# A change to a kernel

A Trainium2 kernel in raw Bass. Each change is traced through the code before it is run; then its result is given, and at the end why.

## The inputs

The reference program's inputs, by name, type and shape:

~~~text
x: float32 [2, 1024, 256]
ctx_512: float32 [2, 77, 128]
g_xattn: float32 [2]
g_ffn: float32 [2]
L0_xattn_Wq: float32 [256, 256]
L0_xattn_bq: float32 [256]
L0_xattn_Wk: float32 [128, 256]
L0_xattn_bk: float32 [256]
L0_xattn_Wv: float32 [128, 256]
L0_xattn_bv: float32 [256]
L0_ffn_w1: float32 [256, 1024]
L0_ffn_b1: float32 [1024]
L0_ffn_w2: float32 [1024, 256]
L0_ffn_b2: float32 [256]
L1_xattn_Wq: float32 [256, 256]
L1_xattn_bq: float32 [256]
L1_xattn_Wk: float32 [128, 256]
L1_xattn_bk: float32 [256]
L1_xattn_Wv: float32 [128, 256]
L1_xattn_bv: float32 [256]
L1_xattn_Wo: float32 [256, 256]
L1_xattn_bo: float32 [256]
L1_ffn_wg: float32 [256, 8]
L1_ffn_w1: float32 [8, 256, 1024]
L1_ffn_b1: float32 [8, 1024]
L1_ffn_w2: float32 [8, 1024, 256]
L1_ffn_b2: float32 [8, 256]
~~~

## The kernel

This version passes the check below. Parts that the changes do not touch are left out, as marked.

~~~python
from contextlib import ExitStack
import concourse.bass as bass
from concourse import mybir
F32 = mybir.dt.float32
F32R = mybir.dt.float32r
BF16 = mybir.dt.bfloat16
I32 = mybir.dt.int32
U32 = mybir.dt.uint32
ALU = mybir.AluOpType
ACT = mybir.ActivationFunctionType
AX_X = mybir.AxisListType.X
P = 128
# ... lines 13 to 19 left out
ROUNDS = ([(0, c) for c in range(4)] + [(1, c) for c in range(4)]
          + [(2, 0), (2, 1), (2, 2), (3, 0), (2, 3), (3, 1), (3, 2), (3, 3), (3, 4)])
PIECES = [(0, 4), (4, 4), (8, 4), (12, 2), (14, 2)]
# ... lines 23 to 26 left out
def flamingo_gated_two_layers(nc, x, ctx_512, g_xattn, g_ffn,
                              Wq0, bq0, Wk0, bk0, Wv0, bv0, w1_0, b1_0, w2_0, b2_0,
                              Wq1, bq1, Wk1, bk1, Wv1, bv1, Wo1, bo1, wg, w1, b1, w2, b2, out):
    B, S, D = x.shape
# ... lines 31 to 35 left out
    NC = NT // 4
    KD = D // P
    PAIRS = FF // (2 * P)
# ... lines 39 to 45 left out
    NB_PAIRS = NC * PAIRS
    RING = 2 * PAIRS
    BLOCKS = [(0, 0, 2), (0, 2, 2)] + [(e, 0, 4) for e in range(1, NE - 1)] + [(NE - 1, 0, 2), (NE - 1, 2, 2)]
# ... lines 49 to 57 left out
    with ExitStack() as ctx:
        def sb(name, shape, dt=F32):
            return ctx.enter_context(nc.sbuf_tensor(name, shape, dt))
        def sem(name):
            return ctx.enter_context(nc.semaphore(name))
        xr = sb("residual", [P, NT, D])
        w_hi = sb("w_hi", [P, RING, 2, 2, 256], F32R)
        w_lo = sb("w_lo", [P, RING, 2, 2, 256], F32R)
        w_raw = sb("w_raw", [P, 2, 2, 2, 256])
        xn = sb("xn", [P, 2, 4, D])
        xT_hi = sb("xT_hi", [P, 2, KD, 512], F32R)
        xT_lo = sb("xT_lo", [P, 2, KD, 512], F32R)
# ... lines 70 to 103 left out
        PS = ctx.enter_context(nc.psum_tensor("PS", [P, 8, 512], F32))
# ... lines 105 to 200 left out
        gate_bf = spare[:, 1568:1616].bitcast(BF16).rearrange("p (a k t) -> p a k t", a=3, k=2)
        b2e_bc = kv[:, 0:NE * D].rearrange("p (e d) -> p e d", e=NE)
        tg_unit = small[:, 19:20]
        b2_hl, ones_b2 = w_lo[0:33, 7, 0, 0, :], w_lo[0:33, 7, 0, 1, 0:P]
        b2_raw = b2_bc[0:33, :]
        ones_hl, bq_pad = w_hi[0:33, 7, 0, 0, 0:P], w_hi[0:33, 7, 0, 1, 0:2 * KP]
        bq_pad = bq_pad.rearrange("p (b k) -> p b k", b=2)
        bq_hl = bq_pad[:, :, 0:KEYS]
        pick_row = w_hi[:, 5, :, :, :].rearrange("p a b c -> p (a b c)").rearrange("p (r n) -> p r n", n=P)
        minus_ident = w_hi[:, 6, 1, 0, 0:P]
        bias_hl, bias_hi = w_hi[:, 6, 0, 0, 0:P], w_hi[:, 6, 0, 1, 0:P]
        gD = view(0, 2, 2, 512)
        yD = view(2048, 2, 4, D)
        tD = view(4096, 4, D)
        T = PS[:, 0:2, :]
        H = PS[:, 2:6, :].rearrange("p (s f) n -> p s f n", s=2)
        O = PS[:, 6:8, :].rearrange("p b (t d) -> p (b t) d", d=D)
        SA_pad = [PS[:, 2 + 2 * i, 0:4 * KP].rearrange("p (t n) -> p t n", t=4) for i in range(2)]
        SA = [s[:, :, 0:KEYS] for s in SA_pad]
        ATA = [PS[:, 3 + 2 * i, :] for i in range(2)]
        SC = PS[:, 2:5, :]
        AT0, AT1, PV = PS[:, 5, :], PS[:, 6, :], PS[:, 7, 0:2 * (P + HH)]
        O_last = PS[:, 1:2, 0:D]
        def turned_bank(r):
            if r in (NR - 2, NR - 1):
                return PS[:, 4 + r - NR, :].rearrange("p (k n) -> p k n", k=KD)
            return T
        def logit_columns_bank(c):
# ... lines 229 to 234 stand in the diff
            return [pair for pair in (i, 3 + i, 6 + i) if pair < HEADS // 2]
        x_loaded = [sem(f"x_loaded{c}") for c in range(NC)]
        ctx_loaded = sem("ctx_loaded")
        wq0_loaded = sem("wq0_loaded")
        b0_loaded = sem("b0_loaded")
        v0_loaded = sem("v0_loaded")
        v1_loaded = sem("v1_loaded")
        query_loaded = sem("query_loaded")
        setup_loaded = sem("setup_loaded")
        late_loaded = sem("late_loaded")
        raw_loaded = [sem(f"raw_loaded{s}") for s in range(2)]
        consts_made = sem("consts_made")
        pool_chain = sem("pool_chain")
        dve_chain = sem("dve_chain")
        act_chain = sem("act_chain")
        setup_psum = sem("setup_psum")
        ctx_copied = sem("ctx_copied")
        wqT_copied = sem("wqT_copied")
        kt_copied = sem("kt_copied")
        kw_copied = sem("kw_copied")
        v0_copied = sem("v0_copied")
        v1_psum = sem("v1_psum")
        v1_copied = sem("v1_copied")
        v1_placed = sem("v1_placed")
        bq_ready = sem("bq_ready")
        ones_ready = sem("ones_ready")
        bias_copied = sem("bias_copied")
        par_ready = sem("par_ready")
        pick_ready = sem("pick_ready")
        vblk_zeroed = sem("vblk_zeroed")
        bo_psum = sem("bo_psum")
        bo_ready = sem("bo_ready")
        keys_placed = sem("keys_placed")
        late_split = sem("late_split")
        tanh_ready = sem("tanh_ready")
        w_hi_ready = sem("w_hi_ready")
        w_lo_ready = sem("w_lo_ready")
        var_ready = sem("var_ready")
        rstd_ready = sem("rstd_ready")
        xn_ready = sem("xn_ready")
        xn_saved = [sem(f"xn_saved{s}") for s in range(2)]
        tr_ready = sem("tr_ready")
# ... lines 277 to 282 stand in the diff
        a_exp = sem("a_exp")
        a_tr = sem("a_tr")
        a_trcopied = sem("a_trcopied")
        a_pv = sem("a_pv")
        x1_ready = sem("x1_ready")
        hid_ready = sem("hid_ready")
        shift_ready = sem("shift_ready")
        bias_split = sem("bias_split")
        knot_ready = sem("knot_ready")
        gelu_ready = sem("gelu_ready")
        rise_ready = sem("rise_ready")
        weighted = sem("weighted")
        grid_ready = sem("grid_ready")
        quant_ready = sem("quant_ready")
        hhi_ready = sem("hhi_ready")
        hlo_ready = sem("hlo_ready")
        hT_used = sem("hT_used")
        half_done = sem("half_done")
        o_free = sem("o_free")
        x2_ready = sem("x2_ready")
        q_ready = sem("q_ready")
        q_copied = sem("q_copied")
        c_scores = sem("c_scores")
        c_shift = sem("c_shift")
        c_exp = sem("c_exp")
        c_trA = sem("c_trA")
        c_trB = sem("c_trB")
        c_copA = sem("c_copA")
# ... lines 311 to 319 left out
        lgT_ready = sem("lgT_ready")
# ... lines 321 to 330 left out
        idx_ready = sem("idx_ready")
# ... lines 332 to 341 left out
        NR = len(ROUNDS)
        def tiles_of(r):
            if r >= NR:
                return INPUTS[min(r - NR, NE)][1:]
# ... lines 346 to 358 left out
        def round_used(eng, r):
            s, c = ROUNDS[r] if r < NR else (4, 0)
            if s == 0:
                eng.wait_ge(a_scores, c + 1)
            elif s == 1:
                eng.wait_ge(hid_ready, PAIRS * (c + 1))
            elif s == 2:
                eng.wait_ge(q_ready, c + 1)
            elif s == 3:
                eng.wait_ge(lgT_ready, c + 1)
            else:
                eng.wait_ge(hid_ready, NB_PAIRS + PAIRS * (r - NR + 1))
        def step_of(G):
            n, p = divmod(G, PAIRS)
            e, first, count = BLOCKS[n]
            r = NR + (n if e == 0 else e + 1)
            return e, p, first, count, r
# ... lines 376 to 384 left out
        def _(sp):
# ... lines 386 to 391 left out
            def rows(src):
# ... lines 393 to 403 left out
            later(bias_rows[B1_0 - 4:B1_0 + 4, :], rows(b1_0))
            later(bias_rows[B1 - 4:B1 - 4 + 8 * NE, :], b1.rearrange("e (r p) -> (e r) p", p=P))
            for at_row, src in ((BQ1, bq1), (BK1, bk1), (BV1, bv1)):
                later(bias_rows[at_row - 4:at_row - 2, :], rows(src))
            for row in (0, 32):
                later(b1_rows[row:row + 8, :], rows(b1_0))
# ... lines 410 to 438 left out
            def place_values(j, h):
                a, b = max(KEYS * h, P * j), min(KEYS * (h + 1), P * (j + 1))
                heads = slice(HD * h, HD * h + HD)
# ... lines 442 to 466 left out
        def _(pool):
# ... lines 468 to 500 left out
            def low_parts(u, a=0, b=2):
                if a == 0:
                    pool.wait_ge(w_hi_ready, u + 1)
                ins = pool.tensor_tensor(w_lo[:, u % RING, a:b, :, :].rearrange("p a b c -> p (a b c)"),
                                         w_raw[:, u % 2, a:b, :, :].rearrange("p a b c -> p (a b c)"),
                                         w_hi[:, u % RING, a:b, :, :].rearrange("p a b c -> p (a b c)").bitcast(F32),
                                         ALU.subtract)
# ... lines 508 to 514 left out
            pool.memset(Vblk[:, :, :, 0:P], 0.0).then_inc(vblk_zeroed, 1)
            power(2)
            for c in range(1, NC):
                pool.wait_ge(a_scores, c + 1)
                low_parts(c - 1, 0, 1)
                power(c + 2)
                low_parts(c - 1, 1, 2)
            low_parts(NC - 1, 0, 1)
            low_parts(NC - 1, 1, 2)
            power(NC + 2)
            power(NC + 3)
            power(2 * NC)
            pool.wait_ge(hT_used, NB_PAIRS)
            flag = dict(allow_small_or_imprecise_dtypes=True)
            pool.iota(iota_e, pattern=[[1, NE]], base=0, channel_multiplier=0, **flag).then_inc(rt_consts, 1)
            pool.iota(tile_of, pattern=[[0, 2], [1, NT]], base=0, channel_multiplier=0, **flag).then_inc(rt_consts, 1)
            pool.iota(places, pattern=[[1, P], [0, 2]], base=0, channel_multiplier=0, **flag).then_inc(rt_consts, 1)
            pool.iota(part1, pattern=[[1, 1]], base=1, channel_multiplier=1, **flag).then_inc(rt_consts, 1)
            link(pool.memset(notfirst, 1.0))
            pool.memset(notfirst[:, :, 0:1], 0.0).then_inc(rt_consts, 1)
            for c in range(NC):
                if c + 1 < NC:
                    power(round_of(2, c + 1))
                low_parts(PAIRS + 2 * c)
                if c >= 1:
                    power(round_of(3, c - 1))
                if c == NC - 1:
                    power(round_of(3, 3))
# ... lines 543 to 553 stand in the diff
                    pool.indirect_dma_start(xn[:, (NR + i) % 2, j, :], None, normed_rows,
                                            bass.IndirectOffsetOnAxis(ap=src_idx[:, a:a + 1].bitcast(U32), axis=0),
                                            bounds_check=TOK - 1, oob_is_err=False).then_inc(gathered[i % 2][j], 16)
            def scatter(e):
                if e == 0:
                    pool.wait_ge(out_init, 16 * len(PIECES))
                else:
                    pool.wait_ge(added, 64 * e)
                for j in range(4):
                    a = 4 * e + j
                    pool.wait_ge(y_ready, a + 1)
                    pool.indirect_dma_start(out_rows,
                                            bass.IndirectOffsetOnAxis(ap=dst_idx[:, a:a + 1].bitcast(U32), axis=0),
                                            yD[:, e % 2, j, :], None, bounds_check=TOK - 1, oob_is_err=False,
                                            compute_op=ALU.add).then_inc(added, 16)
            for i in range(3):
                gather(i)
            for e in range(NE):
                if e + 3 < len(INPUTS):
                    gather(e + 3)
                scatter(e)
            pool.wait_ge(added, 64 * NE)
        @block.scalar
        def _(act):
            def link(ins, n=[0]):
                n[0] += 1
                ins.then_inc(act_chain, 1)
                act.wait_ge(act_chain, n[0])
            def x_hi(r):
                act.wait_ge(tr_ready, r + 1)
                if r >= 2:
# ... lines 585 to 590 stand in the diff
            def x_copy(r):
                act.wait_ge(tr_ready, r + 1)
                if r >= 2:
                    round_used(act, r - 2)
                act.activation((xT_even, xT_odd)[r % 2], T, ACT.Copy).then_inc(xlo_ready, 1)
            def high_parts(u):
                act.wait_ge(raw_loaded[u % 2], 32 * (u // 2 + 1))
                if u == RING - 1:
                    act.wait_ge(a_scores, NC)
                if u >= RING:
                    v = u - RING
                    act.wait_ge(hT_used, NB_PAIRS if v < PAIRS else NB_PAIRS + v + 1)
                act.activation(w_hi[:, u % RING, :, :, :].rearrange("p a b c -> p (a b c)"),
                               w_raw[:, u % 2, :, :, :].rearrange("p a b c -> p (a b c)"),
                               ACT.Copy).then_inc(w_hi_ready, 1)
            act.dma_start(ctx_sb[0:KEYS, :, :], ctx_512.rearrange("b k d -> k b d")).then_inc(ctx_loaded, 16)
            act.dma_start(wk0_sb, Wk0).then_inc(ctx_loaded, 16)
            for at_row, src in ((BK0, bk0), (BQ0, bq0)):
                act.dma_start(bias_rows0[at_row:at_row + 2, :], src.rearrange("(r p) -> r p", p=P)).then_inc(b0_loaded, 16)
            act.wait_ge(setup_psum, 1)
            act.activation(ctxT, PS[:, 2, 0:2 * KEYS].rearrange("p (b k) -> p b k", b=2), ACT.Copy).then_inc(ctx_copied, 1)
            act.wait_ge(setup_psum, 2)
            act.activation(biasT[:, 0:4], PS[:, 4, 320:324], ACT.Copy).then_inc(ctx_copied, 1)
            act.wait_ge(ctx_copied, 2)
            for m in range(KD):
                ins = act.activation(KT0[:, m, :], PS[:, 4, m * 2 * KEYS:(m + 1) * 2 * KEYS], ACT.Identity,
                                     bias=biasT[:, BK0 + m:BK0 + m + 1])
            ins.then_inc(kt_copied, 1)
            act.wait_ge(setup_psum, 3)
            act.activation(wqT, PS[:, 3, :].rearrange("p (k d) -> p k d", k=KD), ACT.Copy).then_inc(wqT_copied, 1)
# ... lines 621 to 623 left out
            act.activation(bq_hl, PS[0:33, 5, 0:2 * KEYS].rearrange("p (b k) -> p b k", b=2), ACT.Copy).then_inc(kw_copied, 1)
            act.activation(KW, PS[:, 6, 0:KD * 2 * KEYS].rearrange("p (m b k) -> p m b k", m=KD, b=2),
                           ACT.Copy).then_inc(kw_copied, 1)
# ... lines 627 to 629 left out
            act.activation(V1[0:KEYS, :, :], PS[0:KEYS, 7, :].rearrange("p (b d) -> p b d", b=2),
                           ACT.Copy).then_inc(v1_copied, 1)
# ... lines 632 to 638 left out
            def first_values():
                act.wait_ge(setup_psum, 5)
                act.wait_ge(tanh_ready, 1)
                act.activation(V0[0:KEYS, :, :], PS[0:KEYS, 6, :].rearrange("p (b d) -> p b d", b=2), ACT.Copy,
                               scale=tg[0:KEYS, 0:1]).then_inc(v0_copied, 1)
            def second_keys():
                act.wait_ge(setup_psum, 6)
                act.activation(biasT[:, 4:NBR], PS[:, 5, 320:320 + NBR - 4], ACT.Copy).then_inc(bias_copied, 1)
                act.wait_ge(bias_copied, 1)
                act.wait_ge(par_ready, 1)
                for h in range(2):
                    ins = act.activation(parbk[:, h, :], biasT[:, BK1:BK1 + KD], ACT.Copy, scale=par[:, h:h + 1])
# ... lines 651 to 656 left out
            for c in range(NC):
# ... lines 658 to 660 left out
                else:
                    x_hi(NC)
# ... lines 663 to 665 left out
                act.activation(eAT[0:KEYS, :], ATA[c % 2][0:KEYS, :], ACT.Copy).then_inc(a_trcopied, 1)
# ... lines 667 to 669 left out
            def apply(r):
                act.wait_ge(shift_ready, 1 if r < 2 * NC else 2)
                act.wait_ge(tr_ready, r - 1)
# ... lines 673 to 679 left out
            def to_grid(g):
# ... lines 681 to 683 left out
                act.activation(aB[:, g % 2, :, :], H[:, g % 2, :, :], ACT.Identity,
                               bias=small[:, 18:19]).then_inc(grid_ready, 1)
            def ffn_output(c):
                act.wait_ge(hT_used, PAIRS * (c + 1))
                act.wait_ge(tr_ready, NC + c + 2)
                act.activation(xn[:, (c + 1) % 2, :, :].bitcast(I32), O, ACT.Copy, scale=256.0).then_inc(o_free, 1)
# ... lines 690 to 694 left out
            act.activation(minus_ident, ident[:, :], ACT.Copy, scale=-1.0).then_inc(minus_ready, 1)
            act.activation(small[:, 20:21], small[:, 16:17], ACT.Gelu)
            to_grid(0)
            for g in range(NB_PAIRS + 1):
                r = NC + g // PAIRS + 1
                if g < NB_PAIRS:
# ... lines 701 to 709 left out
                    if g == PAIRS - 1:
                        act.wait_ge(bo_psum, 1)
                        act.activation(bo_bc[:, :], T[:, 0, 0:D], ACT.Copy).then_inc(bo_ready, 1)
                if g == NB_PAIRS:
                    copy_queries(0)
                if g >= 1:
# ... lines 716 to 719 left out
                    act.activation(hT_hi[:, k % 4, :, :], hB[:, k % 2, :, :].bitcast(I32), ACT.Copy,
# ... lines 721 to 723 left out
                if g < NB_PAIRS:
                    if g % PAIRS == 0:
                        x_hi(r)
# ... lines 727 to 730 left out
            def copy_logits(c):
# ... lines 732 to 735 left out
                act.activation(lgT[0:NE, 0:n], logit_columns_bank(c)[:, 0:n], ACT.Copy).then_inc(lgT_copied, 1)
            for t in range(NT + 2):
                if 1 <= t <= NT:
# ... lines 739 to 742 left out
                    act.activation(eT[:, 0:4, :], AT0.rearrange("p (j n) -> p j n", j=4),
                                   ACT.Copy).then_inc(c_copA, 1)
                    act.wait_ge(c_trB, s + 1)
                    act.activation(eT[:, 4:8, :], AT1.rearrange("p (j n) -> p j n", j=4),
                                   ACT.Copy).then_inc(c_copB, 1)
                    act.wait_ge(c_trA, 2 * s + 2)
                    n = HK - (KJ - 1) * P
                    act.activation(eT[0:n, 8:10, :], AT0[0:n, 0:2 * P].rearrange("p (j n) -> p j n", j=2),
                                   ACT.Copy).then_inc(c_copA, 1)
                c = t // 4
                if t % 4 == 2 and c + 1 < NC:
                    x_hi(round_of(2, c + 1))
                if t % 4 == 3 and c + 1 < NC:
                    copy_queries(c + 1)
                if t in (8, 12, 16):
                    x_hi(round_of(3, TURN_AT[t]))
                if t in COLUMNS_AT:
                    copy_logits(COLUMNS_AT[t])
                if t >= 2:
                    s = t - 2
                    act.wait_ge(c_ctr, s + 1)
                    act.activation(concT[:, s % 2, :, :], AT1[:, 0:256].rearrange("p (k n) -> p k n", k=2),
                                   ACT.Copy).then_inc(c_ctcopied, 1)
                if t == NT:
                    x_hi(round_of(3, 3))
                if t < NT:
                    for i, heads in enumerate((slice(0, 12), slice(12, 16))):
                        act.wait_ge(c_shift, 2 * t + 1 + i)
                        act.activation(eC[:, t % 2, heads, :], eC[:, t % 2, heads, :], ACT.Exp, scale=HD ** -0.5
                                       ).then_inc(c_exp, 1)
                    if t == 0:
                        ffn_output(NC - 1)
                    if t == 1:
                        act.wait_ge(hT_used, NB_PAIRS)
                    if t % 2 == 1:
                        high_parts(PAIRS + t // 2)
            copy_logits(2)
            copy_logits(3)
            x_hi(round_of(3, 4))
            copy_logits(4)
            act.wait_ge(rt_in, 1)
            act.activation(elog, elog, ACT.Exp).then_inc(rt_exp, 1)
# ... lines 785 to 791 stand in the diff
                if G >= 2:
                    act.wait_ge(hlo_ready, NB_PAIRS + G - 1)
                for f in range(2):
                    col = B1 + 8 * e + 2 * p + f
                    act.activation(gD[:, G % 2, f, 0:P * n], H[:, G % 2, f, 0:P * n], ACT.Gelu,
                                   bias=biasT[:, col:col + 1]).then_inc(e_gelu, 1)
                if G in INPUT_AT:
                    x_hi(NR + INPUT_AT.index(G))
                u = 2 * PAIRS + G - LAG - 1
                if 3 * PAIRS <= u < (NE + 1) * PAIRS:
                    high_parts(u)
        @block.vector
        def _(dve):
            marks = [0]
            def mark(ins):
                marks[0] += 1
                ins.then_inc(dve_chain, 1)
                return marks[0]
            def link(ins):
                dve.wait_ge(dve_chain, mark(ins))
            def stats(r):
                stage, c = ROUNDS[r]
                x_ready(dve, stage, c)
                if r >= NS:
                    dve.wait_ge(rstd_ready, r - NS + 1)
                first, n = tiles_of(r)
                for i in range(n):
                    ins = dve.bn_stats(st[:, r % 2, i, :], xr[:, first + i, :])
# ... lines 820 to 825 left out
            def apply(r):
                dve.wait_ge(rstd_ready, r + 1)
                if r >= 2:
                    dve.wait_ge(tr_ready, r - 1)
                if saves_before(r):
                    dve.wait_ge(xn_saved[r % 2], 16 * saves_before(r))
                first, n = tiles_of(r)
                for i in range(n):
                    ins = dve.tensor_scalar(xn[:, r % 2, i, :], xr[:, first + i, :],
                                            mv[:, r % NS, i, 0:1], rstd[:, r % NS, i:i + 1],
                                            ALU.subtract, ALU.mult)
                ins.then_inc(xn_ready, 1)
            def x_lo(r):
                dve.wait_ge(xhi_ready, r - NC + 1)
                n = P * tiles_of(r)[1]
                dve.tensor_tensor(xT_lo[:, r % 2, :, 0:n], turned_bank(r)[:, :, 0:n], xT_hi[:, r % 2, :, 0:n].bitcast(F32),
                                  ALU.subtract).then_inc(xlo_ready, 1)
# ... lines 843 to 857 left out
            dve.tensor_tensor(bq_hl[32:33], PS[32:33, 5, 0:2 * KEYS].rearrange("p (b k) -> p b k", b=2),
                              bq_hl[32:33].bitcast(F32),
                              ALU.subtract).then_inc(bq_ready, 1)
            apply(1)
            stats(2)
            def split_first_bias():
# ... lines 864 to 866 left out
                dve.tensor_tensor(bias_hl[32:40, :], b1_rows[32:40, :], bias_hi[32:40, :].bitcast(F32),
                                  ALU.subtract).then_inc(bias_split, 1)
            def split_queries():
# ... lines 870 to 872 left out
                dve.tensor_tensor(wq_lo[:, :, :], wq1_raw, wq_hi[:, :, :].bitcast(F32), ALU.subtract)
                dve.tensor_tensor(wg_lo[:, :, :], wg_raw[:, :, :], wg_hi[:, :, :].bitcast(F32),
                                  ALU.subtract).then_inc(late_split, 1)
            def output_units():
# ... lines 877 to 881 left out
                dve.tensor_tensor(b2_hl[32:33, :], b2_raw[32:33], b2_hl[32:33, :].bitcast(F32),
                                  ALU.subtract).then_inc(late_split, 1)
                dve.tensor_scalar(tg_unit, tg[:, 2:3], 2.0 ** -8, None, ALU.mult).then_inc(late_split, 1)
            def shifts(r, n):
                dve.wait_ge(rstd_ready, r + n)
                here = slice(r % 4, r % 4 + n)
                at = slice(r % NS, r % NS + n)
                dve.scalar_tensor_tensor(out=shift_by[:, here, :], in0=mv[:, at, :, 0], scalar=-1.0,
# ... lines 890 to 914 left out
            x_lo(NC)
# ... lines 916 to 931 left out
            def interpolate(g):
                k = kB[:, g % 2, :, :]
                dve.wait_ge(gelu_ready, 2 * (g + 1))
                dve.tensor_tensor(k, k, g0B[:, g % 2, :, :], ALU.subtract).then_inc(rise_ready, 1)
# ... lines 936 to 947 left out
            def low_half(g):
# ... lines 949 to 951 left out
                dve.scalar_tensor_tensor(out=hT_lo[:, g % 4, :, :], in0=hB[:, g % 2, :, :].bitcast(I32),
                                         scalar=2.0 ** -8, in1=hT_hi[:, g % 4, :, :].bitcast(F32),
                                         op0=ALU.mult, op1=ALU.subtract).then_inc(hlo_ready, 1)
# ... lines 955 to 1020 left out
            def take_logits(c):
                dve.wait_ge(lg_ready, c + 1)
                first, n = PIECES[c]
                dve.tensor_copy(logits[:, first:first + n, :], logit_rows_bank(c)[:, 0:n, :]).then_inc(lg_copied, 1)
            def top_two(c):
                first, n = PIECES[c]
                here = slice(first, first + n)
                dve.wait_ge(lg_copied, c + 1)
                for t in range(first, first + n):
                    ins = dve.max(top[:, t, :], logits[:, t, :])
                link(ins)
                for t in range(first, first + n):
                    ins = dve.max_index(topi[:, t, :].bitcast(U32), top[:, t, :], logits[:, t, :])
                link(ins)
                link(dve.tensor_copy(ixf[:, :, here], topi[:, here, 0:2].bitcast(U32).rearrange("p t k -> p k t")))
                if c == 0:
                    dve.wait_ge(rt_consts, 5)
                for k in range(2):
                    ins = dve.tensor_tensor(mask_bf[:, :, k, here].rearrange("p e t -> p t e"),
                                            bcast(ixf[:, k, here].unsqueeze(2), [P, n, NE]),
                                            bcast(iota_e.unsqueeze(1), [P, n, NE]), ALU.is_equal)
                return ins
            for t in range(NT + 2):
# ... lines 1044 to 1048 left out
                if t < NT:
                    if t % 4 == 1 and c + 1 < NC:
                        apply(round_of(2, c + 1))
                    if t % 4 == 2 and c + 1 < NC:
                        x_lo(round_of(2, c + 1))
                    if t in APPLY_AT:
                        apply(round_of(3, APPLY_AT[t]))
                if t in TURN_AT:
                    x_lo(round_of(3, TURN_AT[t]))
# ... lines 1058 to 1073 left out
            def last_stats(r):
                first, n = tiles_of(r)
                dve.wait_ge(rstd_ready, r - NS + 1)
                for i in range(n):
                    if i == n - 1:
                        heads_residual(first + i)
                    dve.wait_ge(x3_ready, first + i + 1)
                    ins = dve.bn_stats(st[:, r % 2, i, :], xr[:, first + i, :])
# ... lines 1082 to 1088 left out
            x_lo(r3)
# ... lines 1090 to 1094 left out
            x_lo(r4)
# ... lines 1096 to 1098 left out
            dve.tensor_tensor(elog, logits, bcast(top[:, :, 0:1], [P, NT, NE]), ALU.subtract).then_inc(rt_in, 1)
# ... lines 1100 to 1116 left out
            def rows_hot(part):
                here = slice(4 * part, 4 * part + 4)
                dve.tensor_tensor(onehotB[:, here, :, :], paired(bl[:, 8 * part:8 * part + 8], P),
# ... lines 1120 to 1122 left out
            dve.wait_ge(rt_tile, 1)
            dve.tensor_tensor(sel_tok[:, 1, :, :, :], onehotA, paired(tile_of, 32), ALU.mult).then_inc(rt_sel, 1)
            for q in range(4):
                rows_hot(q)
            dve.wait_ge(rt_exp, 1)
            link(dve.tensor_reduce(sume, elog, AX_X, ALU.add))
            link(dve.reciprocal(sume, sume))
            link(dve.tensor_tensor(elog, elog, bcast(sume.unsqueeze(2), [P, NT, NE]), ALU.mult))
            dve.wait_ge(rt_slots, 1)
            link(dve.tensor_copy(posk, PS[:, 4, 0:32]))
            link(dve.scalar_tensor_tensor(out=posk, in0=PS[:, 4, 32:64], scalar=float(P), in1=posk,
                                          op0=ALU.mult, op1=ALU.add))
            dve.tensor_scalar(src_idx[:, :], posk, 1.0, -1.0, ALU.max, ALU.add).then_inc(idx_ready, 1)
            link(dve.tensor_scalar(scr_idx, posk, 0.0, 2.0 * TOK, ALU.is_equal, ALU.mult))
            dve.wait_ge(idx_ready, 1)
            dve.tensor_tensor(dst_idx[:, :], src_idx[:, :], scr_idx, ALU.add).then_inc(idx_ready, 1)
            for k in range(2):
                m = mask_bf[:, :, k, :].rearrange("p e t -> p t e")
                link(dve.tensor_tensor(maskf.rearrange("p e k t -> p k t e")[:, k, :, :], elog, m, ALU.mult))
                link(dve.tensor_reduce(gval[:, k, :], maskf.rearrange("p e k t -> p k t e")[:, k, :, :],
                                       AX_X, ALU.add))
            link(dve.tensor_tensor(sume, gval[:, 0, :], gval[:, 1, :], ALU.add))
            link(dve.tensor_scalar(sume, sume, GATE_EPS, None, ALU.max))
            link(dve.reciprocal(sume, sume))
            link(dve.tensor_tensor(gval, gval, bcast(sume.unsqueeze(1), [P, 2, NT]), ALU.mult))
            link(dve.tensor_scalar(gval, gval, tg[:, 3:4], None, ALU.mult))
            link(dve.tensor_copy(gate_bf[:, 0, :, :], gval))
            link(dve.tensor_tensor(gleft, gval, gate_bf[:, 0, :, :], ALU.subtract))
# ... lines 1151 to 1157 stand in the diff
                                  ALU.mult).then_inc(rt_hot, 1)
            def split_hidden(G):
                k = NB_PAIRS + G
                n = P * step_of(G)[3]
                dve.wait_ge(e_gelu, 2 * (G + 1))
                dve.wait_ge(hT_used, k - 3)
                dve.tensor_copy(hT_hi[:, k % 4, :, 0:n], gD[:, G % 2, :, 0:n]).then_inc(hhi_ready, 1)
                dve.wait_ge(hhi_ready, k + 1)
                dve.tensor_tensor(hT_lo[:, k % 4, :, 0:n], gD[:, G % 2, :, 0:n],
                                  hT_hi[:, k % 4, :, 0:n].bitcast(F32), ALU.subtract).then_inc(hlo_ready, 1)
            def low_parts(u):
                dve.wait_ge(w_hi_ready, u + 1)
                dve.tensor_tensor(w_lo[:, u % RING, :, :, :].rearrange("p a b c -> p (a b c)"),
                                  w_raw[:, u % 2, :, :, :].rearrange("p a b c -> p (a b c)"),
                                  w_hi[:, u % RING, :, :, :].rearrange("p a b c -> p (a b c)").bitcast(F32),
                                  ALU.subtract).then_inc(w_lo_ready, 1)
            def expert_out(e, tiles, signal, count):
                dve.wait_ge(signal, count)
                t, w = tiles.stop - tiles.start, len(y_of)
                if w:
                    dve.wait_ge(y_ready, y_of[w - 1])
                o = O_last if e == NE - 1 and tiles.start == 3 else O[:, tiles, :]
                dve.tensor_tensor(tD[:, tiles, :], o, bcast(b2e_bc[:, e, :].unsqueeze(1), [P, t, D]),
                                  ALU.add).then_inc(sum_ready, 1)
                dve.wait_ge(sum_ready, w + 1)
                for j in range(tiles.start, tiles.stop):
                    dve.tensor_scalar(yD[:, e % 2, j, :], tD[:, j, :], slot_gate[:, 4 * e + j:4 * e + j + 1],
                                      None, ALU.mult).then_inc(y_ready, 1)
                y_of.append(4 * e + tiles.stop)
            y_of = []
            def block_done(n):
                e, first, count = BLOCKS[n]
                if n == 0:
                    dve.wait_ge(b2e_loaded, 16)
                if e >= 2 and first == 0:
                    dve.wait_ge(added, 64 * (e - 1))
                used = NB_PAIRS + PAIRS * (n + 1)
                if n < len(BLOCKS) - 1:
                    expert_out(e, slice(first, first + count), hT_used, used)
                else:
                    expert_out(e, slice(2, 3), half_done, 1)
                    expert_out(e, slice(3, 4), hT_used, used)
            for G in range(NG + LAG):
                if G < NG:
                    if G - 1 in INPUT_AT:
                        x_lo(NR + INPUT_AT.index(G - 1))
# ... lines 1204 to 1206 left out
                    if G == 6:
                        dve.wait_ge(rt_slots, 2)
                        link(dve.tensor_copy(slot_gate[:, :], slot_sums[:, 64:96]))
                        link(dve.tensor_tensor(slot_gate[:, :], slot_gate[:, :], slot_sums[:, 32:64], ALU.add))
                        dve.tensor_tensor(slot_gate[:, :], slot_gate[:, :], slot_sums[:, 0:32], ALU.add).then_inc(gates_read, 1)
                    u = 2 * PAIRS + G - LAG - 1
                    if 3 * PAIRS <= u < (NE + 1) * PAIRS:
                        low_parts(u)
                if G >= LAG and (G - LAG) % PAIRS == PAIRS - 1:
                    block_done((G - LAG) // PAIRS)
        @block.tensor
        def _(pe):
            def split_mm(o, lhs, rhs, start, stop, skip=False):
                (lh, ll), (rh, rl) = lhs, rhs
                pe.matmul(o, lh, rh, start=start, stop=False, skip_group_check=skip)
                pe.matmul(o, lh, rl, start=False, stop=False, skip_group_check=skip)
                return pe.matmul(o, ll, rh, start=False, stop=stop, skip_group_check=skip)
            def transpose_x(r):
                if r < NR:
                    pe.wait_ge(xn_ready, r + 1)
                if turned_bank(r) is T:
                    T_free()
                else:
                    pe.wait_ge(c_shift, 2 * NT)
                turned[0] += 1
                for i in range(tiles_of(r)[1]):
                    if r >= NR:
                        e = r - NR
# ... lines 1235 to 1246 stand in the diff
                return xT_hi[:, r % 2, k, a:a + n], xT_lo[:, r % 2, k, a:a + n]
            turned, queries, logit_chunks, logit_rows = [0], [0], [0], [0]
            def T_free():
                if turned[0]:
                    pe.wait_ge(xlo_ready, turned[0])
                if queries[0]:
                    pe.wait_ge(q_copied, KD * queries[0])
                if logit_chunks[0]:
                    pe.wait_ge(lgT_copied, logit_chunks[0])
                if logit_rows[0]:
                    pe.wait_ge(lg_copied, logit_rows[0])
            def keep_warm(bank, n):
                for _ in range(n):
                    pe.matmul(PS[:, bank, :].rearrange("p (a b) -> p a b", a=4), ones_bf[:, :],
                              bcast(ones_bf[:, :].unsqueeze(1), [P, 4, P]), start=True, stop=True)
            pe.wait_ge(consts_made, 5)
            keep_warm(4, 6)
            pe.wait_ge(ctx_loaded, 16 * N_CTX)
            for b in range(2):
                ins = pe.transpose(PS[:, 2, KEYS * b:KEYS * (b + 1)], ctx_sb[0:KEYS, b, :], ident[0:KEYS, 0:KEYS])
            ins.then_inc(setup_psum, 1)
            def keys(bank, w):
                for m in range(KD):
                    ins = pe.matmul(PS[:, bank, m * 2 * KEYS:(m + 1) * 2 * KEYS], w[:, P * m:P * m + P],
                                    ctxT.rearrange("p b k -> p (b k)"), start=True, stop=True)
                return ins
            pe.wait_ge(b0_loaded, 32)
            pe.transpose(PS[:, 4, 320:324], bias_rows0[0:4, :], ident[0:4, 0:4])
# ... lines 1275 to 1294 left out
            def attend_scores(c):
                b = c // (NC // 2)
                pe.wait_ge(xlo_ready, c + 1)
# ... lines 1298 to 1337 left out
            attend_scores(0)
            transpose_x(1)
            pe.wait_ge(v0_loaded, 16 * N_V0)
            pe.matmul(PS[0:KEYS, 6, :].rearrange("p (b d) -> p b d", b=2), ones_row[0:1, 0:KEYS],
                      bcast(bv0_row[0:1, :].unsqueeze(1), [1, 2, D]), start=True, stop=False, skip_group_check=True)
            for b in range(2):
                ins = pe.matmul(PS[0:KEYS, 6, D * b:D * b + D], ctxT[:, b, :], wv0_sb, start=False, stop=(b == 1),
                                skip_group_check=True)
            ins.then_inc(setup_psum, 1)
            attend_turn(0)
            pe.wait_ge(setup_loaded, 16 * N_LATER)
            keys(5, wk1_sb)
            pe.transpose(PS[:, 5, 320:320 + NBR - 4], bias_rows[0:NBR - 4, :], ident[0:NBR - 4, 0:NBR - 4]
                         ).then_inc(setup_psum, 1)
            for c in range(1, NC):
                attend_scores(c)
                transpose_x(c + 1)
                attend_values(c - 1)
                attend_turn(c)
            def unit_of(g):
                if g < NB_PAIRS:
                    return g % PAIRS
                e, p = step_of(g - NB_PAIRS)[0:2]
                return (e + 1) * PAIRS + p
            def hidden(g):
                if g < NB_PAIRS:
                    r, first, n = NC + g // PAIRS, 0, 4
                else:
# ... lines 1366 to 1372 stand in the diff
                elif g >= NB_PAIRS + 2:
                    pe.wait_ge(e_gelu, 2 * (g - NB_PAIRS - 1))
                if g == 0:
                    pe.wait_ge(bias_split, 1)
                    pe.wait_ge(pick_ready, 1)
                for f in range(2):
                    if g < NB_PAIRS:
                        pe.matmul(H[:, g % 2, f, :].rearrange("p (a b) -> p a b", a=4),
                                  bias_hl, bcast(pick_row[:, 2 * (g % PAIRS) + f, :].unsqueeze(1), [P, 4, P]),
# ... lines 1382 to 1389 stand in the diff
                n, p = divmod(g, PAIRS)
                pe.wait_ge(hlo_ready, g + 1)
                if p == 0 and 0 < n <= NC:
                    pe.wait_ge(o_free, n)
                elif p == 0 and n > NC:
                    pe.wait_ge(sum_ready, sums_in_front(n - NC))
                if p == 0 and g < NB_PAIRS:
                    pe.wait_ge(late_split, 2)
                    for half in range(2):
                        pe.matmul(O[:, 2 * half:2 * half + 2, :], ones_b2, bcast(b2_hl.unsqueeze(1), [33, 2, D]),
                                  start=True, stop=False, skip_group_check=True)
                tile, count = step_of(g - NB_PAIRS)[2:4] if g >= NB_PAIRS else (0, 4)
                alone = g >= NB_PAIRS + NG - PAIRS
                for i in range(tile, tile + count) if only is None else [only]:
                    for f in range(2):
                        a = P * (i - tile)
                        h = [t[:, g % 4, f, a:a + P] for t in (hT_hi, hT_lo)]
                        w = [a[:, u % RING, 1, f, :] for a in (w_hi, w_lo)]
                        first = p == 0 and f == 0 and (i % 2 == 0 or alone) and g >= NB_PAIRS
                        last = p == PAIRS - 1 and f == 1 and (i % 2 == 1 or alone)
                        ins = split_mm(O_last[:, 0, :] if alone and i == 3 else O[:, i, :], h, w, first, last, skip=True)
                    if i == 2 and g == NB_PAIRS + NG - 1:
                        ins.then_inc(half_done, 1)
                if only != 2:
                    ins.then_inc(hT_used, 1)
            def queries_of(c):
                pe.wait_ge(xlo_ready, round_of(2, c) + 1)
                T_free()
                for m in range(KD):
                    for k in range(KD):
                        w = [a[:, k, P * m:P * m + P] for a in (wq_hi, wq_lo)]
                        ins = split_mm(T[:, m, :], w, xT(round_of(2, c), k), k == 0, k == KD - 1)
                ins.then_inc(q_ready, 1)
                queries[0] += 1
            def scores(t, i):
                b = t // (NT // 2)
                here = slice(P * (t % 4), P * (t % 4) + P)
# ... lines 1427 to 1429 left out
                for pair in score_set(i):
                    m, strip = divmod(pair, 4)
                    rows = slice(32 * strip, 32 * strip + 32)
                    bank, slot = divmod(pair, 3)
                    o = SC[:, bank, 2 * KEYS * slot:2 * KEYS * slot + 2 * KEYS]
                    places.append((o.rearrange("p (h k) -> p h k", h=2), rows, m))
                for o, rows, m in places:
                    ins = pe.matmul(o, qT[rows, m, here], Kpar[rows, m, b, :, :], start=True, stop=True)
                ins.then_inc(c_scores, 1)
            def subtract_halves(r):
                pe.wait_ge(xhi_ready, r - NC + 1)
                pe.wait_ge(minus_ready, 1)
                for k in range(KD):
                    ins = pe.matmul(T[:, k, :], minus_ident, xT_hi[:, r % 2, k, :], start=False, stop=True,
# ... lines 1444 to 1473 left out
            def logits_columns(c):
                r = round_of(3, c)
                pe.wait_ge(xlo_ready, r + 1)
# ... lines 1477 to 1481 left out
                for k in range(KD):
                    ins = split_mm(logit_columns_bank(c)[:, 0:n], (wg_hi[:, k, :], wg_lo[:, k, :]), xT(r, k, 0, n),
# ... lines 1484 to 1613 left out
            transpose_x(NR)
            keep_warm(3, 5)
            for G in range(NG + LAG):
                if G < NG:
# ... lines 1618 to 1622 left out
                    if G in INPUT_AT:
                        transpose_x(NR + INPUT_AT.index(G))
# ... lines 1625 to 1651 left out
~~~

## The check

Each version is built for the chip and then run in the instruction-level simulator with its race detector on. The run must end, and the outputs must be finite and agree with the reference within bounds. A version can fail by a data race, a semaphore race, a deadlock, NaN or inf, wrong values, a read of memory that it has not written, or a refusal by the build. The simulator fills memory that was never written with NaN and refuses most reads of bytes that still belong to an earlier tile.

## Change 1, to the kernel above

~~~diff
--- before.py
+++ after.py
@@ -229,6 +229,8 @@
             return T[0:NE, 0, :] if c < 3 else PS[0:NE, 4, 256 * (c - 3):256 * (c - 2)]
         def logit_rows_bank(c):
             return LG if c < 3 else PS[:, 7, 288 + 16 * (c - 3):304 + 16 * (c - 3)].rearrange("p (t e) -> p t e", t=2)
+        def first_tile(i):
+            return PS[:, i, 0:KD * P].rearrange("p (k n) -> p k n", k=KD)
         slot_sums = PS[:, 7, 0:96]
         LG = PS[:, 1, 0:4 * NE].rearrange("p (t e) -> p t e", t=4)
         def score_set(i):
@@ -277,6 +279,8 @@
         minus_ready = sem("minus_ready")
         rest_ready = sem("rest_ready")
         xhi_ready = sem("xhi_ready")
+        first_turned = sem("first_turned")
+        first_hi = sem("first_hi")
         xlo_ready = sem("xlo_ready")
         a_scores = sem("a_scores")
         a_max = sem("a_max")
@@ -543,11 +547,11 @@
                 low_parts(PAIRS + 2 * c + 1)
             power(round_of(3, 4))
             def gather(i):
+                pool.wait_ge(tr_ready, NR + i - 1)
                 if i == 0:
-                    pool.wait_ge(idx_ready, 1)
                     for r in (NR, NR + 1):
                         pool.wait_ge(xn_saved[r % 2], 16 * saves_before(r))
-                pool.wait_ge(tr_ready, NR + i - 1)
+                    pool.wait_ge(idx_ready, 1)
                 e, first, count = INPUTS[i]
                 for j in range(count):
                     a = 4 * e + first + j
@@ -585,6 +589,13 @@
                     round_used(act, r - 2)
                 n = P * tiles_of(r)[1]
                 act.activation(xT_hi[:, r % 2, :, 0:n], turned_bank(r)[:, :, 0:n], ACT.Copy).then_inc(xhi_ready, 1)
+            def first_x_hi():
+                act.wait_ge(first_turned, 1)
+                round_used(act, NR - 2)
+                act.activation(xT_hi[:, NR % 2, :, 0:P], first_tile(0), ACT.Copy).then_inc(first_hi, 1)
+                act.wait_ge(tr_ready, NR + 1)
+                act.activation(xT_hi[:, NR % 2, :, P:2 * P], first_tile(1),
+                               ACT.Copy).then_inc(xhi_ready, 1)
             def x_rest(r):
                 act.wait_ge(rest_ready, r - NC)
                 act.activation(xT_lo[:, r % 2, :, :], T, ACT.Copy).then_inc(xlo_ready, 1)
@@ -785,7 +796,7 @@
             act.wait_ge(rt_consts, 5)
             act.wait_ge(rt_tile, 1)
             act.activation(sel_tok[:, 0, :, :, :], onehotA, ACT.Copy, scale=part1).then_inc(rt_sel, 1)
-            x_hi(NR)
+            first_x_hi()
             for G in range(NG):
                 e, p, _, n, _ = step_of(G)
                 act.wait_ge(hid_ready, NB_PAIRS + G + 1)
@@ -1151,7 +1162,15 @@
             link(dve.tensor_copy(gate_bf[:, 1, :, :], gleft))
             link(dve.tensor_tensor(gleft, gleft, gate_bf[:, 1, :, :], ALU.subtract))
             link(dve.tensor_copy(gate_bf[:, 2, :, :], gleft))
-            x_lo(NR)
+            for i in range(2):
+                here = slice(P * i, P * i + P)
+                if i == 0:
+                    dve.wait_ge(first_hi, 1)
+                else:
+                    dve.wait_ge(xhi_ready, NR - NC + 1)
+                ins = dve.tensor_tensor(xT_lo[:, NR % 2, :, here], first_tile(i),
+                                        xT_hi[:, NR % 2, :, here].bitcast(F32), ALU.subtract)
+            ins.then_inc(xlo_ready, 1)
             def gate_selection(a):
                 dve.tensor_tensor(sel_gate[:, a, :, :, :], onehotA,
                                   paired(gate_bf[:, a, :, :].rearrange("p k t -> p (k t)"), 32),
@@ -1235,12 +1254,15 @@
                         pe.wait_ge(gathered[e % 2][i], 16 * sum(1 for q in range(e % 2, e + 1, 2) if INPUTS[q][2] > i))
                     for k in range(KD):
                         o, i_n = turned_bank(r)[:, k, P * i:P * i + P], xn[:, r % 2, i, P * k:P * k + P]
+                        if r == NR:
+                            o = first_tile(i)[:, k, :]
                         if NC < r <= 2 * NC:
                             ins = pe.matmul(o, i_n, ident[:, :], start=(i == 0), stop=False, is_transpose=True,
                                             skip_group_check=True)
                         else:
                             ins = pe.transpose(o, i_n, ident[:, :])
                     if r == NR and i < 1:
+                        ins.then_inc(first_turned, 1)
                         keep_warm(3, 3)
                 ins.then_inc(tr_ready, 1)
             def xT(r, k, a=0, n=512):
@@ -1366,7 +1388,11 @@
                     _, _, first, n, r = step_of(g - NB_PAIRS)
                     first -= INPUTS[r - NR][1]
                 u = unit_of(g)
-                pe.wait_ge(xlo_ready, r + 1)
+                rest_last = g in (0, NB_PAIRS)
+                if rest_last:
+                    pe.wait_ge(xhi_ready, r - NC + 1)
+                else:
+                    pe.wait_ge(xlo_ready, r + 1)
                 pe.wait_ge(w_lo_ready, u + 1)
                 if 2 <= g < NB_PAIRS:
                     pe.wait_ge(grid_ready, g - 1)
@@ -1382,8 +1408,18 @@
                                   start=True, stop=False)
                     for k in range(KD):
                         w = [a[:, u % RING, 0, k, P * f:P * f + P] for a in (w_hi, w_lo)]
-                        ins = split_mm(H[:, g % 2, f, 0:P * n], w, xT(r, k, P * first, P * n), k == 0 and g >= NB_PAIRS,
-                                       k == KD - 1)
+                        o, rows, first_one = H[:, g % 2, f, 0:P * n], xT(r, k, P * first, P * n), k == 0 and g >= NB_PAIRS
+                        if rest_last:
+                            for i in range(2):
+                                pe.matmul(o, w[i], rows[0], start=(first_one and i == 0), stop=False)
+                        else:
+                            ins = split_mm(o, w, rows, first_one, k == KD - 1)
+                if rest_last:
+                    pe.wait_ge(xlo_ready, r + 1)
+                    for f in range(2):
+                        for k in range(KD):
+                            ins = pe.matmul(H[:, g % 2, f, 0:P * n], w_hi[:, u % RING, 0, k, P * f:P * f + P],
+                                            xT(r, k, P * first, P * n)[1], start=False, stop=(k == KD - 1))
                 ins.then_inc(hid_ready, 1)
             def project(g, only=None):
                 u = unit_of(g)
~~~

### Trace

1. Inventory, in diff order.
 - `first_tile(i)`: a new PSUM view, bank i, columns 0:256, shaped [P, 2, 128].
 - New semaphores `first_turned` and `first_hi`.
 - `gather`: the order of the Pool waits on `tr_ready`, `xn_saved`, `idx_ready`.
 - `first_x_hi`: two ACT copies, banks 0 and 1, into `xT_hi` slot NR%2; increments `first_hi`, then `xhi_ready`. It replaces `x_hi(NR)`.
 - DVE: `x_lo(NR)` becomes two subtractions into `xT_lo` slot NR%2, with one `xlo_ready` increment.
 - `transpose_x`: for r == NR the output goes to `first_tile(i)`; `first_turned` is incremented after tile 0.
 - `hidden`: for g 0 and NB_PAIRS it waits on `xhi_ready` first, issues the hi-row products, then waits on `xlo_ready` and issues the low-row products. H banks 2 and 3.

2. Constants. ROUNDS has 4+4+9 = 17 entries, so NR = 17 and NR%2 = 1. T is two banks indexed by k, and `xT_hi` is indexed by KD the same way. The O view fits 4 tiles of D in two banks, so D = 256 and KD = 2. T's readers for copies cover [P, 2, 512]. NC is 4: ROUNDS has four chunks in each of the first stages, and (2, 3) is the last chunk of stage 2. NR-NC+1 = 14. Block (0, 0, 2) has two tiles, and `step_of` gives r = NR for it.

3. Do the new operands fit? `first_tile(0)` is [P, 2, 128]; `xT_hi[:, 1, :, 0:P]` is [P, 2, 128]. Tile 1 goes to columns 128:256. Transpose outputs `first_tile(i)[:, k, :]` are [P, 128] inside one bank. ACT and DVE may read PSUM, and DVE has only one PSUM input, since the other is `xT_hi`. The reads cover exactly what was written: k = 0 and 1 for each tile. The data layout in xT is what `x_hi` produced earlier. Legal and fully written.

4. Gather waits. The set for i = 0 is unchanged: `tr_ready` ≥ 16, both `xn_saved`, `idx_ready` ≥ 1; only the order moved. For i ≥ 1 the wait on `tr_ready` stays. All are monotone counts, and Pool does nothing between them, so neither an order nor a cycle can be gained or lost.

5. Round 17 on PE. `T_free()` still runs, because `turned_bank(17)` is T. Old readers of banks 0 and 1 (xT copies, queries, logit columns and rows) are covered by its four waits. i = 0: two transposes to bank 0, and the k = 1 one increments `first_turned` to 1. Then `keep_warm(3, 3)` in bank 3. i = 1: two transposes to bank 1, the last raising `tr_ready` to 18. Does `first_turned` cover k = 0 too? The Trainium skill (TensorE) says matmuls complete in program order, so yes.

6. Could ACT collide with PE? ACT reads bank 0 after `first_turned` while PE writes bank 3 or bank 1. The PSUM page forbids two engines on one bank and quadrant together; these are different banks. In the old layout each tile touched both banks, and that is exactly what the new view removes. ACT's second copy waits `tr_ready` ≥ 18 and reads bank 1, with PE's writes to it done.

7. DVE against ACT. DVE i = 0 reads bank 0 after `first_hi` ≥ 1, so ACT has finished bank 0 and may be in bank 1. DVE i = 1 waits `xhi_ready` ≥ 14, raised by the second copy. First copy raises only `first_hi`, so `xhi_ready` still rises once for this round, and later `x_hi` counts hold.

8. Is the old content of slot 1 free? Round 15 is (3, 3), so `round_used(act, 15)` waits `lgT_ready` ≥ 4, before the first ACT write. DVE's write of `xT_lo` follows `first_hi`, hence follows that wait. The hi columns written by ACT and the columns read by DVE match per tile.

9. Reuse of T afterwards. `turned[0]` is 18 after this call, and the next `T_free()` waits `xlo_ready` ≥ 18, raised by DVE's second subtraction. DVE is a strict FIFO, so its first subtraction is not still reading behind it. By then ACT's reads are done through `xhi_ready`. Closed.

10. `hidden(0)`: r = 4, wait `xhi_ready` ≥ 1, raised by `x_hi(NC)`. The bias matmul starts bank 2 (f = 0) and later bank 3 (f = 1). Products hi·hi and lo·hi for k = 0, 1 use start=False, as `first_one` is false for g = 0. After `xlo_ready` ≥ 5, w_hi·x_lo for k = 0, 1 closes each bank with stop at k = 1. Is a product lost? `split_mm` had lh·rh, lh·rl, ll·rh; all three are present. Two groups are open at once but in different banks, so neither start clears the other's bits.

11. `hidden(NB_PAIRS)`: r = 17, `xhi_ready` ≥ 14. Each f has start=True only at k = 0, i = 0. N is 256, matching the later matmuls. `ins` is the final low-row product, and `hid_ready` rises once. ACT reads H only after that.

12. Which ordering did the late `xlo_ready` wait supply? At g = NB_PAIRS it placed `hidden`'s own first write of banks 2 and 3 behind all earlier DVE work. DVE work up to `idx_ready` remains ordered: DVE raises `idx_ready`, Pool gathers, PE waits `gathered`, transposes, ACT copies. Between `idx_ready` and the new DVE loop, the printed operations (`dst_idx`, `maskf`, `gval`, `gate_bf`) use no PS operand. The slot sums of bank 4 are copied to `posk` before that. g = NB_PAIRS+1 uses banks 4 and 5 and still waits on `xlo_ready`.

13. The same at g = 0: banks 2 and 3 served attention as SA[0] and ATA[0], last for c = 2. The ATA[0] copy on ACT precedes `x_hi(NC)`, which stands in the c loop's later branch. The SA reader lines are left out; PE's turning of c = 2 uses their exponentials, and it precedes this in PE's program. c = 3 uses banks 4 and 5, met first at g = 1, which keeps its full wait. No printed line opens a race.

14. Deadlock? `xlo_ready` 5 comes from `x_lo(NC)` on DVE, needing only `xhi_ready` 1. Round 4 fails `NC < r`, so it does not need PE's `subtract_halves`. Round 17 needs PE's transposes, already issued. `first_x_hi` waits on nothing PE issues after `hidden`. No cycle.

15. Values: only the fp32 accumulation order changes in two pairs, a difference at rounding level. A quantised step or a close routing choice could amplify it, but no line shows that.

16. Weighing: no certain fault was found. The riskiest access is the early write of banks 2 and 3 in `hidden(NB_PAIRS)`; `pool.wait_ge(idx_ready, 1)` followed by the `gathered` wait closes it, with residual doubt on the left-out attention readers at g = 0. The forecast is a pass.

Verdict before the run: it passes the check (chance of passing: 87 in 100).

### Result

The version passed the check. It also gave the right result on a Trainium2 chip.

## Why change 1 passed

A near version failed with a data race:

~~~text
PsumBankConflict: PSUM bank conflict (core 0): PE WRITE(PS) and the earlier Activation READ(PS) both use PSUM bank 0, partitions 0-31, and nothing orders them: the earlier instruction is Activation instruction #269 and engine PE is only synchronized with Activation instructions through #268.
Prior Instruction I-1187 : ACT Activation wait:S[lgT_ready]>=4 out=[dt.float32r@xT_hi_set+1024:[[2048, 128], [512, 2], [1, 128]]] in=[dt.float32@PS_set:[[4096, 128], [512, 2], [1, 128]], 0, 1, 0] func=ActivationFunctionType.Copy  update:S[first_hi]++1
[cut]
~~~

From that version to this one:

~~~diff
--- before.py
+++ after.py
@@ -230,4 +230,6 @@
         def logit_rows_bank(c):
             return LG if c < 3 else PS[:, 7, 288 + 16 * (c - 3):304 + 16 * (c - 3)].rearrange("p (t e) -> p t e", t=2)
+        def first_tile(i):
+            return PS[:, i, 0:KD * P].rearrange("p (k n) -> p k n", k=KD)
         slot_sums = PS[:, 7, 0:96]
         LG = PS[:, 1, 0:4 * NE].rearrange("p (t e) -> p t e", t=4)
@@ -591,7 +593,7 @@
                 act.wait_ge(first_turned, 1)
                 round_used(act, NR - 2)
-                act.activation(xT_hi[:, NR % 2, :, 0:P], turned_bank(NR)[:, :, 0:P], ACT.Copy).then_inc(first_hi, 1)
+                act.activation(xT_hi[:, NR % 2, :, 0:P], first_tile(0), ACT.Copy).then_inc(first_hi, 1)
                 act.wait_ge(tr_ready, NR + 1)
-                act.activation(xT_hi[:, NR % 2, :, P:2 * P], turned_bank(NR)[:, :, P:2 * P],
+                act.activation(xT_hi[:, NR % 2, :, P:2 * P], first_tile(1),
                                ACT.Copy).then_inc(xhi_ready, 1)
             def x_rest(r):
@@ -1167,5 +1169,5 @@
                 else:
                     dve.wait_ge(xhi_ready, NR - NC + 1)
-                ins = dve.tensor_tensor(xT_lo[:, NR % 2, :, here], turned_bank(NR)[:, :, here],
+                ins = dve.tensor_tensor(xT_lo[:, NR % 2, :, here], first_tile(i),
                                         xT_hi[:, NR % 2, :, here].bitcast(F32), ALU.subtract)
             ins.then_inc(xlo_ready, 1)
@@ -1253,4 +1255,6 @@
                     for k in range(KD):
                         o, i_n = turned_bank(r)[:, k, P * i:P * i + P], xn[:, r % 2, i, P * k:P * k + P]
+                        if r == NR:
+                            o = first_tile(i)[:, k, :]
                         if NC < r <= 2 * NC:
                             ins = pe.matmul(o, i_n, ident[:, :], start=(i == 0), stop=False, is_transpose=True,
~~~

The riskiest place is the overlap inside round NR = 17. ACT copies tile 0 after `first_turned`, while PE goes on to `keep_warm(3, 3)` and the transposes of tile 1, with no wait for that copy. What keeps this safe is the address: `o = first_tile(i)[:, k, :]` puts both k halves of tile 0 in bank 0 and both of tile 1 in bank 1.

The near version wrote through `turned_bank(r)[:, k, P * i:P * i + P]`, where k picks the bank, so each tile touched banks 0 and 1. Its message shows this: the ACT read that updates `first_hi` has the input pattern `[512, 2], [1, 128]`, 128 columns in each of two banks. The conflicting PE write to bank 0 is likely tile 1's k = 0 transpose, into columns 128:256; the message does not name that instruction. The columns are disjoint, yet the PSUM page's rule is by bank and 32-partition quadrant: a different address in the same bank and quadrant still collides.

DVE is covered too: it reads bank 0 after `first_hi` and bank 1 after `xhi_ready` reaches 14. Reuse waits in `T_free()` for `xlo_ready` of 18. In the kernel before the change, ACT waited for `tr_ready` of 18, after both tiles, so nothing overlapped.

The trace in hindsight. Step 6 decided it: it set ACT's bank 0 read against PE's bank 3 and bank 1 writes, and said "In the old layout each tile touched both banks", which is the near version's fault. Recounted: NR = 17, round 15 is (3, 3), `xhi_ready` 14, `xlo_ready` 18 and `tr_ready` 16 and 18 all hold. Step 13 rested on left-out lines for the attention readers of banks 2 and 3; the simulator pass settles that ordering for the checker. The pass and the right result on a chip settle step 15's doubt about reordered sums for the inputs run; other inputs are not run.

To carry over. When a PSUM hand-off is split so that a reader starts on one tile while PE writes the next, list the banks each tile touches through every dimension of its view. Disjoint columns of one bank do not separate the two engines, so give each tile its own bank or a wait.
